# A change to a kernel

A Trainium2 kernel in raw Bass. Each change is traced through the code before it is run; then its result is given, and at the end why.

## The inputs

From the reference program:

~~~python
kernel_name = 'mk_decoder_preln_d1_seqx_r4_7b2e3e'
~~~

The reference program's inputs, by name, type and shape:

~~~text
x: float32 [4, 512, 512]
ctx_512: float32 [4, 1601, 128]
L0_attn_wq: float32 [512, 512]
L0_attn_bq: float32 [512]
L0_attn_wk: float32 [512, 512]
L0_attn_bk: float32 [512]
L0_attn_wv: float32 [512, 512]
L0_attn_bv: float32 [512]
L0_attn_wo: float32 [512, 512]
L0_attn_bo: float32 [512]
L0_xattn_Wq: float32 [512, 512]
L0_xattn_Wkv_expand: float32 [1024, 128]
L0_xattn_Wout: float32 [512, 512]
L0_ffn_proj1: float32 [2048, 512]
L0_ffn_proj1_bias: float32 [2048]
L0_ffn_proj2: float32 [512, 2048]
L0_ffn_proj2_bias: float32 [512]
L0_ffn_gate_w: float32 [512, 8]
~~~

## The kernel

This version passes the check below. Parts that the changes do not touch are left out, as marked.

~~~python
from contextlib import ExitStack
import concourse.bass as bass
from concourse import mybir
F32 = mybir.dt.float32
F32R = mybir.dt.float32r
BF16 = mybir.dt.bfloat16
ALU = mybir.AluOpType
ACT = mybir.ActivationFunctionType
AX = mybir.AxisListType
P = 128
BATCH = 4
SEQ = 512
DIM = 512
HEAD = 32
LATENT = 128
HIDDEN = 2048
KT = DIM // P
GROUPS = 4
HPG = 4
SELF, CROSS, FFN = 0, 1, 2
WQ, WK, WV, WO = range(4)
WKV2, WO2, WQ2 = 0, 1, 2
CTX_SLICE = 2
CHUNKS = HIDDEN // P
CHUNK = 2 * DIM
CHUNK_ORDER = [6, 7, 4, 5, 0, 1, 2, 3] + list(range(8, CHUNKS))
STACK = 3 * HEAD
SCALE = float(HEAD) ** -0.5
EPS = 1e-5
MASKED = -1e30
SCORES_AT = (0.0, 0.045)
MAX_AT = (0.08, 0.043)
VALUES_AFTER, SUMS_AFTER = 0.08, 0.12
K_AT = ((0.0, 0.16), (0.0, 0.2), (0.05, 0.4), (0.0, 0.2))
V_HERE_AT = ((0.16, 0.25), (0.25, 0.34))
V_NEXT_AT = ((0.25, 0.5), (0.5, 0.76))
OUT_AT = (0.36, 0.80)
STATS_AT = (0.1, 0.25, 0.4, 0.55)
AGGREGATE_AT = 0.65
NORMED_AT = (0.9, 0.95)
NORM_AT = (0.3, 0.42, 0.56, 0.70)
TURN_MAX_AT = 0.82
DIVIDE_AT = 0.83
Q_AT = (0.84, 1.0)
RAW_AT = (0.25, 0.09)
OUTPUT_AT = 0.1
LAG = 0.04
EARLY = 6
SMALL = 5
DMA = 16
LAST = 2 * BATCH - 1
STACKED = 4 * DMA
STORED = 2 * DMA
MAXED = 2 * DMA
def decoder_layer(nc, x, ctxT, wT, bq, bk, bv, bo, wq2T, wkv2T, wo2T, p1T, b1, p2T, b2, out, scratch):
    x_t = x.rearrange("b (t p) n -> b p t n", p=P)
    out_t = out.rearrange("b (t p) n -> b p t n", p=P)
    ctx = ExitStack()
    with ctx:
        def sem(name):
            return ctx.enter_context(nc.semaphore(name))
        def sb(name, shape, dt, scope=ctx):
            return scope.enter_context(nc.sbuf_tensor(name, shape, dt))
        x_res = sb("x_res", [P, BATCH * KT, DIM], F32)
        xn = sb("xn", [P, 2, DIM], F32)
        xTH = sb("xTH", [P, KT, SEQ], F32R)
        xTL = sb("xTL", [P, KT, SEQ], F32R)
        raw = sb("raw", [P, CHUNK], F32)
        ident = sb("ident", [P, P], F32)
        ones = sb("ones", [P, HEAD], F32)
        identb = sb("identb", [P, P], BF16)
        mask_qk = sb("mask_qk", [P, P], BF16)
        mask_kq = sb("mask_kq", [P, P], BF16)
        stats = sb("stats", [P, KT, 6], F32)
        mv = sb("mv", [P, KT, 2], F32)
        veps = sb("veps", [P, KT], F32)
        rstd = sb("rstd", [P, KT], F32)
        mhalf = sb("mhalf", [P, KT], F32)
        spare = sb("spare", [P, 1], F32)
        epsc = sb("epsc", [P, KT], F32)
        b1c = sb("b1c", [P, CHUNKS], F32)
        bqc = sb("bqc", [P, GROUPS], F32)
        bkc = sb("bkc", [P, GROUPS], F32)
        m_cols = sb("m_cols", [P, HPG * KT], F32)
        attn = ExitStack()
        WH = sb("WH", [P, 4, KT, DIM], F32R, attn)
        stackQ = sb("stackQ", [P, 2, HPG, SEQ], F32R, attn)
        stackK = sb("stackK", [P, 2, HPG, SEQ], F32R, attn)
        WL = sb("WL", [P, 4, KT, DIM], F32R, attn)
        PT = sb("PT", [P, 8, SEQ], F32, attn)
        oTH = sb("oTH", [P, GROUPS, SEQ], F32R, attn)
        oTL = sb("oTL", [P, GROUPS, SEQ], F32R, attn)
        stage = sb("stage", [P, 2, SEQ], F32R, attn)
        m_row = sb("m_row", [HPG * KT, 2, P], F32R, attn)
        V = sb("V", [P, KT, DIM], F32, attn)
        oT = sb("oT", [P, SEQ], F32, attn)
        bv_b = sb("bv_b", [P, DIM], F32, attn)
        bo_b = sb("bo_b", [P, DIM], F32, attn)
        attn.close()
        ffn = ExitStack()
        FH = sb("FH", [P, CHUNKS, CHUNK], F32R, ffn)
        FL = sb("FL", [P, CHUNKS, CHUNK], F32R, ffn)
        hid = sb("hid", [P, 2, SEQ], F32, ffn)
        hidH = sb("hidH", [P, 2, SEQ], F32R, ffn)
        hidL = sb("hidL", [P, 2, SEQ], F32R, ffn)
        b2_b = sb("b2_b", [P, DIM], F32, ffn)
        raw2 = sb("raw2", [P, CHUNK], F32, ffn)
        ffn.close()
        stH, stL = stage[:, 0, :], stage[:, 1, :]
        PS = ctx.enter_context(nc.psum_tensor("PS", [P, 8, 512], F32))
        S_BANK, T_BANK, O_BANK, R_BANK, G_BANK = 0, 2, 4, 5, 6
        ACC_BANK, H_BANK = 0, 4
        x_loaded = sem("x_loaded")
        x_rest_loaded = sem("x_rest_loaded")
        stored = [sem("q_stored"), sem("k_stored")]
        small_loaded = sem("small_loaded")
        w_loaded = [sem(f"w_loaded{m}") for m in range(4)]
        consts = sem("consts")
        wH_ready = sem("wH_ready")
        w_ready = sem("w_ready")
        raw_loaded = [sem("raw_loaded0"), sem("raw_loaded1")]
        raw_high = sem("raw_high")
        raw_split = sem("raw_split")
        spare_done = sem("spare_done")
        stats_done = sem("stats_done")
        mv_done = sem("mv_done")
        veps_done = sem("veps_done")
        rstd_done = sem("rstd_done")
        xn_done = sem("xn_done")
        bo_added = sem("bo_added")
        g_full = sem("g_full")
        g_high = sem("g_high")
        g_done = sem("g_done")
        stack_in = [sem("stack_in0"), sem("stack_in1")]
        m_high = sem("m_high")
        m_in = [sem("m_in0"), sem("m_in1")]
        s_full = sem("s_full")
        s_done = sem("s_done")
        t_full = sem("t_full")
        p_ready = sem("p_ready")
        p_used = sem("p_used")
        r_done = sem("r_done")
        o_done = sem("o_done")
        oH_done = sem("oH_done")
        oL_done = sem("oL_done")
        fw_loaded = [sem("fw_loaded0"), sem("fw_loaded1")]
        fwH_ready = sem("fwH_ready")
        fw_ready = sem("fw_ready")
        f_full = sem("f_full")
        f_high = sem("f_high")
        f_done = sem("f_done")
        h_full = sem("h_full")
        h_gelu = sem("h_gelu")
        h_high = sem("h_high")
        h_ready = sem("h_ready")
        h_used = sem("h_used")
        y_done = sem("y_done")
        b2_loaded = sem("b2_loaded")
        b2_added = sem("b2_added")
        out_stored = sem("out_stored")
        def use(b, k):
            if isinstance(b, int) and b < 0:
                return {10: 0, 11: 1, 12: 2, 13: 3, 15: 4, 16: 5, 18: 6, 19: 7, 22: 8, 23: 9, 20: 10, 21: 11}[k]
            if isinstance(b, int) and b == 0 and k < 3:
                return 12 + k
            if isinstance(b, int) and b == LAST and k > 9:
                return LAST * 24 + 8 + {10: 10, 11: 11, 12: 12, 13: 13, 14: 14, 17: 15}[k]
            if isinstance(b, int) and b > LAST:
                return LAST * 24 + 8 + 16 + (k - 3)
            return b * 24 + (8 + k)
        def bank(k, b):
            return G_BANK + (use(b, k) if isinstance(b, int) else 8 + k) % 2
        def use_xT(b, t):
            return b - 1, 10 + t
        def use_Q(b, g):
            return [(b - 1, 15), (b - 1, 18), (b - 1, 23), (b, 8)][g]
        def use_K(b, g):
            return [(b - 1, 16), (b - 1, 19), (b, 0), (b, 9)][g]
        def use_m(b, g):
            return [(b - 1, 22), (b, 7), (b, 14), (b, 17)][g]
        def use_V(b, t):
            return [(b - 1, 20), (b - 1, 21), (b, 1), (b, 2)][t]
        def use_Wo(b, t):
            return b + 1, 3 + t
        def units(b, g):
            return b * GROUPS + g
        def high_count(b, k):
            return b * 12 + (9 + {0: 1, 8: 2, 9: 3, 10: 4, 11: 5, 12: 6, 13: 7, 15: 8, 16: 9, 18: 10, 19: 11, 23: 12}[k])
        def G(n):
            return PS[:, bank(n[1], n[0]), :]
        def F(t):
            return PS[:, G_BANK + t % 2, :]
        def residual(row):
            return x_res[:, bass.ds(row, 1), :].rearrange("p o n -> p (o n)")
        def H(b, i):
            return PS[:, (ACC_BANK if isinstance(b, int) and b == 0 and i < 2 else H_BANK) + i % 2, :]
        def fraw(i):
            return (raw, raw2)[i % 2][:, :]
        def preceding(b, g):
            return (b, g - 1) if g else (b - 1, GROUPS - 1)
        def following(b, g, d):
            return (b, g + d) if g + d < GROUPS else (b + 1, g + d - GROUPS)
        def batches(eng, slot):
            def batch(b, layer, after):
                for g in range(GROUPS):
                    slot(b, g, layer, after)
            batch(0, SELF, SELF)
            with eng.Fori(1, BATCH - 1) as b:
                batch(b, SELF, SELF)
            batch(BATCH - 1, SELF, CROSS)
            batch(BATCH, CROSS, CROSS)
            with eng.Fori(BATCH + 1, LAST) as b:
                batch(b, CROSS, CROSS)
            batch(LAST, CROSS, FFN)
        def layers_ahead(g, layer, after):
            return [layer if g + d < GROUPS else after if after != FFN else None for d in (1, 2, 3)]
        def has_before(b):
            return not (isinstance(b, int) and b == 0)
        def spread(kind, window, n, tile=0):
            first, last = window
            return [(first + (last - first) * i / n, kind, tile, i) for i in range(n)]
        def pe_order(b, g, layer, after):
            layer1, layer2, layer3 = layers_ahead(g, layer, after)
            work = []
            for j in range(HPG * KT):
                at = SCORES_AT[0] + j * SCORES_AT[1]
                work.append((at, "scores", j // HPG, j % HPG))
                if j % HPG == HPG - 1:
                    work += [(at + VALUES_AFTER, "values", j // HPG, 0), (at + SUMS_AFTER, "sums", j // HPG, 0)]
                if layer1 is not None:
                    work.append((MAX_AT[0] + j * MAX_AT[1], "max", j // KT, j % KT))
            if layer1 is not None:
                work.append((TURN_MAX_AT, "turn_max", 0, 0))
            if layer2 is not None:
                work += spread("K", K_AT[g], KT if layer2 == SELF else 1)
            if layer3 is not None:
                work += spread("Q", Q_AT, KT)
            if g == 0:
                for t in range(2):
                    work += spread("V", V_HERE_AT[t], KT if layer == SELF else 1, 2 + t)
                if has_before(b):
                    for t in range(KT):
                        step = (OUT_AT[1] - OUT_AT[0]) / KT
                        work += spread("out", (OUT_AT[0] + t * step, OUT_AT[0] + (t + 1) * step), GROUPS, t)
            if g == 1:
                work += [(NORM_AT[t], "norm", t, 0) for t in range(KT)]
            if g == GROUPS - 1 and after != FFN:
                for t in range(2):
                    work += spread("V'", V_NEXT_AT[t], KT if after == SELF else 1, t)
            return sorted(work, key=lambda piece: piece[0])
        def queries(layer, k):
            return k * P if layer == CROSS else 0
        def keys(layer, q):
            return (q + 1) * P if layer == CROSS else SEQ
        def half(n):
            return raw[:, n % 2 * DIM:n % 2 * DIM + DIM]
        RAW = []
        for k in range(KT):
            RAW.append(((BATCH - 1, 1), [(half(k), wq2T[k * P:(k + 1) * P, :])],
                        WH[:, WQ2, k, :], WL[:, WQ2, k, :], use(*use_V(BATCH - 1, 3)) + 1))
        for k in range(2):
            RAW.append(((BATCH - 1, 1), [(half(k), wkv2T[:, k * DIM:(k + 1) * DIM])],
                        WH[:, WKV2, k, :], WL[:, WKV2, k, :], use(*use_Q(BATCH - 1, 3)) + 1))
        RAW.append(((BATCH - 1, 1), [(half(0), ctxT[0, :, 0:SEQ])],
                    WH[:, 0, CTX_SLICE, :], WL[:, 0, CTX_SLICE, :], use(*use_Q(BATCH - 1, 3)) + 1))
        FIRST_CTX = len(RAW)
        for k in range(KT):
            RAW.append(((BATCH - 1, 2), [(half(k + 1), wo2T[k * P:(k + 1) * P, :])],
                        WH[:, WO2, k, :], WL[:, WO2, k, :], use(*use_K(BATCH - 1, 3)) + 1))
        CTX_FROM = len(RAW)
        CTX_OFFSET = CTX_FROM - BATCH
        def raws_of(b, g, layer, after):
            found = [(n if n < CTX_FROM else n + BATCH - 1, src, high, low, free)
                     for n, (at, src, high, low, free) in enumerate(RAW)
                     if isinstance(b, int) and at == (b, g)]
            if g == 1 and layer == CROSS and after == CROSS:
                src = ctxT[bass.ds(b + (1 - BATCH), 1), :, 0:SEQ].rearrange("o p n -> (o p) n")
                found = [(b + CTX_OFFSET, [(half(0), src)], WH[:, 0, CTX_SLICE, :], WL[:, 0, CTX_SLICE, :],
                          use(*use_K(b, GROUPS - 1)) + 1)]
            return found
        def chunk_loads(i, buf):
            j = CHUNK_ORDER[i]
            return [(buf[:, 0:DIM].rearrange("p (k n) -> p k n", k=KT),
                     p1T.rearrange("(k p) n -> p k n", p=P)[:, :, j * P:(j + 1) * P]),
                    (buf[:, DIM:CHUNK], p2T[j * P:(j + 1) * P, :])]
        for i in range(EARLY):
            free = use(*(use_Wo(BATCH - 1, 3), use_Q(LAST, 3), use_K(LAST, 3))[i // 2])
            RAW.append(((LAST, i // 2), chunk_loads(i, raw),
                        FH[:, CHUNK_ORDER[i], :], FL[:, CHUNK_ORDER[i], :], free + 1))
        RAW_TOTAL = len(RAW) + BATCH - 1
        def raw_arrival(n):
            if not (isinstance(n, int) and (n < CTX_FROM or n >= CTX_FROM + BATCH - 1)):
                return raw_loaded[0], n * DMA + (-CTX_FROM + (CTX_FROM + 1) // 2 + 1) * DMA
            if n < CTX_FROM:
                return raw_loaded[n % 2], (n // 2 + 1) * DMA
            chunk = n - (RAW_TOTAL - EARLY)
            return raw_loaded[0], ((CTX_FROM + 1) // 2 + BATCH - 1 + 2 * (chunk + 1)) * DMA
        block = ctx.enter_context(nc.Block())
        @block.sync
        def _(sp):
            sp.dma_start(x_res[:, 0:KT, :], x_t[0]).then_inc(x_loaded, DMA)
            for m, buf in ((WQ, PT[:, 0:4, :]), (WK, PT[:, 4:8, :]), (WV, V[:, :, :])):
                sp.dma_start(buf, wT[m].rearrange("(k p) n -> p k n", p=P)).then_inc(w_loaded[m], DMA)
            sp.wait_ge(w_ready, KT)
            sp.dma_start(PT[:, 0:4, :], wT[WO].rearrange("(k p) n -> p k n", p=P)).then_inc(w_loaded[WO], DMA)
            sp.dma_start(x_res[:, KT:BATCH * KT, :].rearrange("p (b t) n -> p b t n", b=BATCH - 1),
                         x.rearrange("b (t p) n -> p b t n", p=P)[:, 1:BATCH]).then_inc(x_rest_loaded, DMA)
            def store_parts(b, g, is_k):
                sp.wait_ge(g_done, use(*(use_K if is_k else use_Q)(b, g)) + 1)
                for part in range(2):
                    sp.dma_start(scratch[int(is_k), g % 2, part].rearrange("r h n -> h r n"),
                                 stage[:, part, :].bitcast(F32)).then_inc(stored[int(is_k)], DMA)
            def load_stacks(b, g):
                par = g % 2
                if not (isinstance(b, int) and b == 0 and g < 2):
                    sp.wait_ge(t_full, b * 64 + 16 * (g - 1))
                for is_k, stack in ((0, stackQ), (1, stackK)):
                    if is_k:
                        sp.wait_ge(stored[1], b * (GROUPS * STORED) + (g + 1) * STORED)
                    pair, single = (HEAD, 0) if is_k else (0, 2 * HEAD)
                    sp.dma_start(stack[pair:pair + 2 * HEAD, par, :, :].bitcast(F32),
                                 scratch[is_k, par].rearrange("s r h n -> (s r) h n")).then_inc(stack_in[par], DMA)
                    sp.dma_start(stack[single:single + HEAD, par, :, :].bitcast(F32),
                                 scratch[is_k, par, 0]).then_inc(stack_in[par], DMA)
            def store_max(b, g):
                par = g % 2
                sp.wait_ge(g_done, use(*use_m(b, g)) + 1)
                for j in range(2):
                    sp.dma_start(stackQ[STACK + j:STACK + j + 1, par, :, :].bitcast(F32).rearrange("o h n -> o (h n)"),
                                 m_row[:, j, :].bitcast(F32)).then_inc(m_in[par], DMA)
            for g in range(2):
                store_parts(0, g, False)
                store_parts(0, g, True)
                load_stacks(0, g)
            store_max(0, 0)
            store_parts(0, 2, False)
            def slot(b, g, layer, after):
                layer1, layer2, layer3 = layers_ahead(g, layer, after)
                if layer2 is not None:
                    store_parts(*following(b, g, 2), True)
                    load_stacks(*following(b, g, 2))
                if layer1 is not None:
                    store_max(*following(b, g, 1))
                if layer3 is not None:
                    store_parts(*following(b, g, 3), False)
            batches(sp, slot)
            sp.wait_ge(g_full, use(*use_Wo(LAST, KT - 1)) + 1)
            sp.dma_start(b2_b[:, :], b2).then_inc(b2_loaded, DMA)
            for i in range(EARLY, CHUNKS):
                if i == EARLY + 1:
                    sp.wait_ge(raw_split, RAW_TOTAL)
                elif i > EARLY + 1:
                    sp.wait_ge(fw_ready, i - 1 - EARLY)
                for dst, src in chunk_loads(i, fraw(i)):
                    sp.dma_start(dst, src).then_inc(fw_loaded[i % 2], DMA)
            with sp.Fori(0, BATCH) as b:
                sp.wait_ge(y_done, b * KT + KT)
                sp.dma_start(out_t[bass.ds(b, 1)].rearrange("o p t n -> (o p) t n"),
                             x_res[:, bass.ds(b * KT, KT), :]).then_inc(out_stored, DMA)
            sp.wait_ge(out_stored, DMA * BATCH)
        @block.gpsimd
        def _(pool):
            pool.memset(ident[:, :], 0.0).then_inc(consts, 1)
            pool.memset(identb[:, :], 0.0).then_inc(consts, 1)
            pool.memset(mask_qk[:, :], 0.0).then_inc(consts, 1)
            pool.memset(mask_kq[:, :], 0.0).then_inc(consts, 1)
            pool.memset(mhalf[:, :], -0.5).then_inc(consts, 1)
            pool.memset(epsc[:, :], EPS).then_inc(consts, 1)
            pool.memset(ones[:, :], 1.0).then_inc(consts, 1)
            pool.wait_ge(consts, 7)
            pool.memset(stackK[STACK:STACK + 2, :, :, :].bitcast(F32), 1.0).then_inc(consts, 1)
            pool.wait_ge(consts, 8)
            for t in (ident, identb):
                pool.affine_select(out=t[:, :], in_=t[:, :], compare_op=ALU.not_equal, fill=1.0,
                                   base=0, pattern=[[-1, P]], channel_multiplier=1).then_inc(consts, 1)
            pool.affine_select(out=mask_qk[:, :], in_=mask_qk[:, :], compare_op=ALU.is_ge, fill=MASKED,
                               base=0, pattern=[[-1, P]], channel_multiplier=1).then_inc(consts, 1)
            pool.affine_select(out=mask_kq[:, :], in_=mask_kq[:, :], compare_op=ALU.is_ge, fill=MASKED,
                               base=0, pattern=[[1, P]], channel_multiplier=-1).then_inc(consts, 1)
            def root(b):
                pool.wait_ge(mv_done, b * KT + KT)
                pool.tensor_tensor(veps[:, :], mv[:, :, 1], epsc[:, :], ALU.add).then_inc(veps_done, 1)
                pool.wait_ge(veps_done, b + 1)
                pool.tensor_tensor(rstd[:, :], veps[:, :], mhalf[:, :], ALU.pow).then_inc(rstd_done, 1)
            def add_bo(b):
                for t in range(KT):
                    pool.wait_ge(xn_done, b * KT + (t + 1))
                    tile = residual(b * KT + t)
                    pool.tensor_tensor(tile, tile, bo_b[:, :], ALU.add).then_inc(bo_added, 1)
            def pass_raws(raws):
                ahead = 2 if len(raws) > 1 and len(raws[0][1]) == 1 else 1
                def load(n, src, *_):
                    if not (isinstance(n, int) and n < ahead):
                        pool.wait_ge(raw_split, n - (ahead - 1))
                    for dst, part in src:
                        pool.dma_start(dst, part).then_inc(raw_loaded[n % 2 if ahead == 2 else 0], DMA)
                for r in raws[:ahead]:
                    load(*r)
                for i, (n, src, high, low, _) in enumerate(raws):
                    pool.wait_ge(raw_high, n + 1)
                    pool.tensor_tensor(low, src[0][0] if len(src) == 1 else raw[:, :], high.bitcast(F32),
                                       ALU.subtract).then_inc(raw_split, 1)
                    if i + ahead < len(raws):
                        load(*raws[i + ahead])
            def low_output(b, g):
                pool.wait_ge(oH_done, units(b, g) + 1)
                pool.tensor_tensor(oTL[:, g, :], oT[:, :], oTH[:, g, :].bitcast(F32),
                                   ALU.subtract).then_inc(oL_done, 1)
            root(0)
            pool.wait_ge(small_loaded, DMA * SMALL)
            add_bo(0)
            def slot(b, g, layer, after):
                if not (isinstance(b, int) and b == 0 and g == 0):
                    low_output(*preceding(b, g))
                if g == 2 and after == SELF:
                    add_bo(b + 1)
                raws = raws_of(b, g, layer, after)
                if raws:
                    pass_raws(raws)
                if g == 0:
                    root(b + 1)
            batches(pool, slot)
            low_output(2 * BATCH - 1, GROUPS - 1)
            def ffn_norm(b):
                root(b + 2 * BATCH)
                for t in range(KT):
                    pool.wait_ge(xn_done, b * KT + (2 * BATCH * KT + t + 1))
                    tile = residual(b * KT + t)
                    pool.tensor_tensor(tile, tile, b2_b[:, :], ALU.add).then_inc(b2_added, 1)
            pool.wait_ge(b2_loaded, DMA)
            for t in range(KT):
                pool.wait_ge(xn_done, 2 * BATCH * KT + t + 1)
                pool.tensor_tensor(x_res[:, t, :], x_res[:, t, :], b2_b[:, :], ALU.add).then_inc(b2_added, 1)
# ... lines 434 to 436 left out
        def _(act):
            for dst, src in ((bqc[:, :], bq), (bkc[:, :], bk), (bv_b[:, :], bv), (bo_b[:, :], bo), (b1c[:, :], b1)):
                act.dma_start(dst, src).then_inc(small_loaded, DMA)
            def high_weight(m, buf):
                act.wait_ge(w_loaded[m], DMA)
                for k in range(KT):
                    nc.scalar.activation(WH[:, m, k, :], buf[:, k, :], ACT.Copy).then_inc(wH_ready, 1)
            def high_xT(b, t):
                n = use_xT(b, t)
                act.wait_ge(g_full, use(*n) + 1)
                nc.scalar.activation(xTH[:, :, t * P:(t + 1) * P],
                                     G(n).rearrange("p (k n) -> p k n", k=KT), ACT.Copy).then_inc(g_high, 1)
            def high_QK(b, g, is_k, layer):
                n = (use_K if is_k else use_Q)(b, g)
                act.wait_ge(g_full, use(*n) + 1)
                if is_k:
                    act.wait_ge(stored[0], b * (GROUPS * STORED) + (g + 1) * STORED)
                elif not (isinstance(b, int) and b == 0 and g == 0):
                    act.wait_ge(stored[1], b * (GROUPS * STORED) + g * STORED)
                if layer == SELF:
                    nc.scalar.activation(stH, G(n), ACT.Identity,
                                         bias=(bkc if is_k else bqc)[:, g:g + 1]).then_inc(g_high, 1)
                else:
                    nc.scalar.activation(stH, G(n), ACT.Copy).then_inc(g_high, 1)
            def high_output(b, g):
                act.wait_ge(o_done, units(b, g) + 1)
                if g == 0:
                    act.wait_ge(g_full, b * 24 + (8 + 7))
                nc.scalar.activation(oTH[:, g, :], oT[:, :], ACT.Copy).then_inc(oH_done, 1)
            def high_raw(n, src, high, _, free):
                act.wait_ge(g_full, free)
                act.wait_ge(*raw_arrival(n))
                nc.scalar.activation(high, src[0][0] if len(src) == 1 else raw[:, :], ACT.Copy).then_inc(raw_high, 1)
# ... lines 470 to 482 left out
            def slot(b, g, layer, after):
                layer1, layer2, layer3 = layers_ahead(g, layer, after)
                work = [piece for piece in pe_order(b, g, layer, after) if piece[1] in ("scores", "norm")]
                if layer2 is not None:
                    work.append((K_AT[g][1], "K", 0, 0))
                if layer3 is not None:
                    work.append((Q_AT[1], "Q", 0, 0))
                if not (isinstance(b, int) and b == 0 and g == 0):
                    work.append((OUTPUT_AT, "output", 0, 0))
                raws = raws_of(b, g, layer, after)
                work += [(RAW_AT[0] + i * RAW_AT[1], "raw", i, 0) for i in range(len(raws))]
# ... lines 494 to 514 left out
            def high_fT(b, t):
                act.wait_ge(f_full, b * KT + (t - (KT - 1)))
                nc.scalar.activation(xTH[:, :, t * P:(t + 1) * P],
                                     F(t).rearrange("p (k n) -> p k n", k=KT), ACT.Copy).then_inc(f_high, 1)
            def gelu(b, i):
                act.wait_ge(h_full, b * CHUNKS + (i + 1))
                if not (isinstance(b, int) and b == 0 and i < 2):
                    act.wait_ge(h_ready, b * CHUNKS + (i - 1))
                j = CHUNK_ORDER[i]
                nc.scalar.activation(hid[:, i % 2, :], H(b, i), ACT.Gelu,
                                     bias=b1c[:, j:j + 1]).then_inc(h_gelu, 1)
            def high_chunk(i):
                act.wait_ge(fw_loaded[i % 2], DMA * 2 * ((i - EARLY) // 2 + 1))
                nc.scalar.activation(FH[:, CHUNK_ORDER[i], :], fraw(i), ACT.Copy).then_inc(fwH_ready, 1)
# ... lines 529 to 544 left out
        def _(pe):
            def product(dst, wH, wL, mH, mL, first, last):
                nc.tensor.matmul(dst, wH, mH, start=first, stop=False)
                nc.tensor.matmul(dst, wH, mL, start=False, stop=False)
                return nc.tensor.matmul(dst, wL, mH, start=False, stop=last)
            def take_bank(n):
                if not (isinstance(n[0], int) and use(*n) < 2):
                    pe.wait_ge(g_done, use(*n) - 1)
            def transpose_x(b, t):
                n = use_xT(b, t)
                take_bank(n)
                pe.wait_ge(xn_done, b * KT + (t + 1))
                for k in range(KT):
                    mm = nc.tensor.transpose(G(n)[:, k * P:(k + 1) * P], xn[:, t % 2, k * P:(k + 1) * P], ident[:, :])
                mm.then_inc(g_full, 1)
# ... lines 560 to 632 left out
            def transpose_max(b, g):
                n = use_m(b, g)
                take_bank(n)
                pe.wait_ge(s_done, b * 64 + 16 * (g + 1))
                nc.tensor.transpose(G(n)[0:HPG * KT, 0:P], m_cols[:, :], ident[:, :]).then_inc(g_full, 1)
            def four_heads(dst, k, layer, lhs):
                q0 = queries(layer, k)
                for h in range(HPG):
                    mm = nc.tensor.matmul(PS[h * HEAD:(h + 1) * HEAD, dst, q0:SEQ], lhs(h),
                                          PT[:, (4 * k + h) % 8, q0:SEQ], start=k == 0, stop=k == KT - 1)
                return mm
            def weigh_values(b, g, k, layer):
                if g == 0:
                    pe.wait_ge(g_done, use(*use_V(b, k)) + 1)
                if k == 0 and not (isinstance(b, int) and b == 0 and g == 0):
                    pe.wait_ge(o_done, units(b, g))
                pe.wait_ge(p_ready, b * 64 + (16 * g + 4 * k + 4))
                four_heads(O_BANK, k, layer, lambda h: V[:, k, (g * HPG + h) * HEAD:(g * HPG + h + 1) * HEAD])
            def sum_rows(b, g, k, layer):
                four_heads(R_BANK, k, layer, lambda h: ones[:, :]).then_inc(p_used, 1)
# ... lines 653 to 669 left out
            def slot(b, g, layer, after):
# ... lines 671 to 673 left out
                for _, kind, i, j in pe_order(b, g, layer, after):
# ... lines 675 to 680 left out
                    elif kind == "max":
                        scores_for_max(*following(b, g, 1), i, j, layer1)
                    elif kind == "turn_max":
                        transpose_max(*following(b, g, 1))
                    elif kind == "K":
# ... lines 686 to 699 left out
            def transpose_f(b, t):
                if isinstance(b, int) and b == 1 and t < 2:
                    pe.wait_ge(g_done, use(*use_Wo(LAST, KT - 1)) + 1)
                else:
                    pe.wait_ge(f_done, b * KT + (t - 1 - KT))
                pe.wait_ge(xn_done, b * KT + (2 * BATCH * KT + t + 1))
                for k in range(KT):
                    mm = nc.tensor.transpose(F(t)[:, k * P:(k + 1) * P], xn[:, t % 2, k * P:(k + 1) * P], ident[:, :])
                mm.then_inc(f_full, 1)
# ... lines 709 to 724 left out
            def down(b, i):
                j = CHUNK_ORDER[i]
                pe.wait_ge(h_ready, b * CHUNKS + (i + 1))
                if i == 0 and isinstance(b, int) and b == 0:
                    pe.wait_ge(h_gelu, 2)
                elif i == 0:
                    pe.wait_ge(y_done, b * KT)
                for t in range(KT):
                    rows = slice(t * P, (t + 1) * P)
                    mm = product(PS[:, ACC_BANK + t, :], hidH[:, i % 2, rows], hidL[:, i % 2, rows],
                                 FH[:, j, DIM:CHUNK], FL[:, j, DIM:CHUNK], i == 0, i == CHUNKS - 1)
                mm.then_inc(h_used, 1)
# ... lines 737 to 761 left out
        def _(dve):
            def low_weight(m, buf, k):
                dve.wait_ge(wH_ready, m * KT + k + 1)
                nc.vector.tensor_tensor(WL[:, m, k, :], buf[:, k, :], WH[:, m, k, :].bitcast(F32),
                                        ALU.subtract).then_inc(w_ready, 1)
            def row_of(b, layer):
                return b * KT - layer * BATCH * KT
            def norm_stats(t, first_row):
                nc.vector.bn_stats(stats[:, t, :], residual(first_row + t)).then_inc(stats_done, 1)
            def norm_aggregate(b):
                dve.wait_ge(stats_done, b * KT + KT)
                nc.vector.memset(spare[:, :], 0.0).then_inc(spare_done, 1)
                for t in range(KT):
                    nc.vector.bn_aggr(mv[:, t, :], stats[:, t, :]).then_inc(mv_done, 1)
            def norm_moments(b, first_row):
                for t in range(KT):
                    norm_stats(t, first_row)
                norm_aggregate(b)
            def normed(b, t, first_row):
                if t == 0:
                    dve.wait_ge(rstd_done, b + 1)
                nc.vector.tensor_scalar(xn[:, t % 2, :], residual(first_row + t), mv[:, t, 0:1], rstd[:, t:t + 1],
                                        ALU.subtract, ALU.mult).then_inc(xn_done, 1)
            def low_xT(b, t):
                n = use_xT(b, t)
                dve.wait_ge(g_high, high_count(*n))
                nc.vector.tensor_tensor(xTL[:, :, t * P:(t + 1) * P], G(n).rearrange("p (k n) -> p k n", k=KT),
                                        xTH[:, :, t * P:(t + 1) * P].bitcast(F32), ALU.subtract).then_inc(g_done, 1)
            def low_QK(b, g, is_k, layer):
                n = (use_K if is_k else use_Q)(b, g)
                dve.wait_ge(g_high, high_count(*n))
                if layer == SELF:
                    nc.vector.scalar_tensor_tensor(out=stL, in0=G(n), scalar=(bkc if is_k else bqc)[:, g:g + 1],
                                                   in1=stH.bitcast(F32), op0=ALU.add,
                                                   op1=ALU.subtract).then_inc(g_done, 1)
                else:
                    nc.vector.tensor_tensor(stL, G(n), stH.bitcast(F32), ALU.subtract).then_inc(g_done, 1)
            def take_V(b, t, layer):
                n = use_V(b, t)
                dve.wait_ge(g_full, use(*n) + 1)
                if layer == SELF:
                    nc.vector.tensor_tensor(V[:, t, :], G(n), bv_b[:, :], ALU.add).then_inc(g_done, 1)
                else:
                    nc.vector.tensor_copy(V[:, t, :], G(n)).then_inc(g_done, 1)
            def add_residual(b, t, layer):
                n = use_Wo(b, t)
                dve.wait_ge(g_full, use(*n) + 1)
                if layer == SELF:
                    dve.wait_ge(bo_added, b * KT + (t + 1))
                tile = residual(row_of(b, layer) + t)
                nc.vector.tensor_tensor(tile, tile, G(n), ALU.add).then_inc(g_done, 1)
            def maximum(b, g, h, q, layer):
                dve.wait_ge(s_full, b * 64 + (16 * g + 4 * h + q + 1))
                nc.vector.tensor_reduce(m_cols[:, h * KT + q:h * KT + q + 1],
                                        PS[:, S_BANK + q % 2, 0:keys(layer, q)], AX.X, ALU.max).then_inc(s_done, 1)
            def take_max(b, g):
                n = use_m(b, g)
                dve.wait_ge(g_full, use(*n) + 1)
                if not (isinstance(b, int) and b == 0 and g == 0):
                    pb, pg = preceding(b, g)
                    dve.wait_ge(m_in[pg % 2], pb * (2 * MAXED) + MAXED * (pg // 2 + 1))
                rows = G(n)[0:HPG * KT, 0:P]
                nc.vector.tensor_scalar(m_row[:, 0, :], rows, -1.0, None, ALU.mult).then_inc(m_high, 1)
                dve.wait_ge(m_high, units(b, g) + 1)
                nc.vector.scalar_tensor_tensor(out=m_row[:, 1, :], in0=rows, scalar=-1.0,
                                               in1=m_row[:, 0, :].bitcast(F32), op0=ALU.mult,
                                               op1=ALU.subtract).then_inc(g_done, 1)
            def divide(b, g):
                dve.wait_ge(p_used, b * 16 + (4 * g + 4))
                if not (isinstance(b, int) and b == 0 and g == 0):
                    dve.wait_ge(oL_done, units(b, g))
                nc.vector.reciprocal(oT[:, :], PS[:, R_BANK, :]).then_inc(r_done, 1)
                dve.wait_ge(r_done, units(b, g) + 1)
                nc.vector.tensor_tensor(oT[:, :], PS[:, O_BANK, :], oT[:, :], ALU.mult).then_inc(o_done, 1)
# ... lines 836 to 865 left out
            def slot(b, g, layer, after):
                layer1, layer2, layer3 = layers_ahead(g, layer, after)
                work = [piece for piece in pe_order(b, g, layer, after) if piece[1] in ("max", "turn_max")]
                work.append((DIVIDE_AT, "divide", 0, 0))
                if layer2 is not None:
                    work.append((K_AT[g][1] + LAG, "K", 0, 0))
                if layer3 is not None:
                    work.append((Q_AT[1] + LAG, "Q", 0, 0))
                if g == 0:
                    work += [(V_HERE_AT[t][1] + LAG, "V", 2 + t, 0) for t in range(2)]
                    if has_before(b):
                        step = (OUT_AT[1] - OUT_AT[0]) / KT
                        work += [(OUT_AT[0] + (t + 1) * step, "out", t, 0) for t in range(KT)]
                    work += [(STATS_AT[t], "stats", t, 0) for t in range(KT)]
                    work.append((AGGREGATE_AT, "aggregate", 0, 0))
                    work += [(NORMED_AT[t], "normed", t, 0) for t in range(2)]
                if g == 1:
                    work += [(NORM_AT[t] + LAG, "norm", t, 0) for t in range(KT)]
                    work += [(NORM_AT[t] + LAG, "normed", t + 2, 0) for t in range(2)]
                if g == GROUPS - 1 and after != FFN:
                    work += [(V_NEXT_AT[t][1] + LAG, "V'", t, 0) for t in range(2)]
                for _, kind, i, j in sorted(work, key=lambda piece: piece[0]):
                    if kind == "max":
                        maximum(*following(b, g, 1), i, j, layer1)
                    elif kind == "turn_max":
                        take_max(*following(b, g, 1))
                    elif kind == "divide":
# ... lines 893 to 916 left out
            def low_chunk(i):
                dve.wait_ge(fwH_ready, i + 1 - EARLY)
                j = CHUNK_ORDER[i]
                nc.vector.tensor_tensor(FL[:, j, :], fraw(i), FH[:, j, :].bitcast(F32),
                                        ALU.subtract).then_inc(fw_ready, 1)
            def low_fT(b, t):
                dve.wait_ge(f_high, b * KT + (t + 1 - KT))
                nc.vector.tensor_tensor(xTL[:, :, t * P:(t + 1) * P], F(t).rearrange("p (k n) -> p k n", k=KT),
                                        xTH[:, :, t * P:(t + 1) * P].bitcast(F32), ALU.subtract).then_inc(f_done, 1)
            def split_hidden(b, i):
                dve.wait_ge(h_gelu, b * CHUNKS + (i + 1))
                if not (isinstance(b, int) and b == 0 and i < 2):
                    dve.wait_ge(h_used, b * CHUNKS + (i - 1))
                nc.vector.tensor_copy(hidH[:, i % 2, :], hid[:, i % 2, :]).then_inc(h_high, 1)
                dve.wait_ge(h_high, b * CHUNKS + (i + 1))
                nc.vector.tensor_tensor(hidL[:, i % 2, :], hid[:, i % 2, :], hidH[:, i % 2, :].bitcast(F32),
                                        ALU.subtract).then_inc(h_ready, 1)
            def norm_first(b):
                for t in (0, 1):
                    normed(b + 2 * BATCH, t, b * KT)
            def norm_transposed(b):
                for t in range(KT):
                    low_fT(b, t)
                    if t < 2:
                        normed(b + 2 * BATCH, t + 2, b * KT)
            def take_out(b):
                dve.wait_ge(h_used, b * CHUNKS + CHUNKS)
                for t in range(KT):
                    dve.wait_ge(b2_added, b * KT + (t + 1))
                    tile = residual(b * KT + t)
                    nc.vector.tensor_tensor(tile, tile, PS[:, ACC_BANK + t, :], ALU.add).then_inc(y_done, 1)
# ... lines 948 to 966 left out
_WEIGHTS = ("L0_attn_wq", "L0_attn_wk", "L0_attn_wv", "L0_attn_wo")
def kernel(**inputs):
# ... lines 969 to 971 left out
    def rows(name):
        return np.ascontiguousarray(np.broadcast_to(np.asarray(inputs[name]), (P, DIM)))
    def columns(name):
        return np.ascontiguousarray(np.asarray(inputs[name]).reshape(-1, P).T)
    def turned(name):
        return np.ascontiguousarray(np.swapaxes(np.asarray(inputs[name]), -1, -2))
# ... lines 978 to 994 left out
    args = [nc.dram_tensor(n, a.shape, mybir.dt.from_np(a.dtype), kind="ExternalInput").ap() for n, a in arrays.items()]
    out = nc.dram_tensor("out", (BATCH, SEQ, DIM), F32, kind="ExternalOutput").ap()
    scratch = nc.dram_tensor("scratch", (2, 2, 2, HEAD, HPG, SEQ), F32, kind="Internal").ap()
# ... lines 998 to 1001 left out
~~~

## The check

Each version is built for the chip and then run in the instruction-level simulator with its race detector on. The run must end, and the outputs must be finite and agree with the reference within bounds. A version can fail by a data race, a semaphore race, a deadlock, NaN or inf, wrong values, a read of memory that it has not written, or a refusal by the build. The simulator fills memory that was never written with NaN and refuses most reads of bytes that still belong to an earlier tile. The race detector takes semaphore waits and drains, with what follows from them, as order. Queue order serves between TensorE's matmuls and transposes, except in the row-tile case below; on another engine it does not order a compute instruction's write after an earlier compute instruction's read, whatever the distance. It also counts as data races, when nothing orders them, two engines on one PSUM bank and 32-partition quadrant, reads included; two matmuls from different row tiles of one tiling mode into one bank and quadrant; and two Pool instructions in which different Q7 cores both read or both write the same 16 partitions, the cores being counted from each operand's start partition. A wait on an engine's compute instruction covers its earlier compute instructions. Most reads of SBUF or PSUM bytes last written under another tensor's name are refused, padding included.

## Change 1, to the kernel above

~~~diff
--- before.py
+++ after.py
@@ -29,21 +29,21 @@
 EPS = 1e-5
 MASKED = -1e30
 SCORES_AT = (0.0, 0.045)
-MAX_AT = (0.08, 0.043)
+MAX_AT = (0.03, 0.042)
 VALUES_AFTER, SUMS_AFTER = 0.08, 0.12
 K_AT = ((0.0, 0.16), (0.0, 0.2), (0.05, 0.4), (0.0, 0.2))
 V_HERE_AT = ((0.16, 0.25), (0.25, 0.34))
-V_NEXT_AT = ((0.25, 0.5), (0.5, 0.76))
-OUT_AT = (0.36, 0.80)
+V_NEXT_AT = ((0.25, 0.46), (0.46, 0.68))
+OUT_AT = (0.36, 0.78)
 STATS_AT = (0.1, 0.25, 0.4, 0.55)
 AGGREGATE_AT = 0.65
 NORMED_AT = (0.9, 0.95)
-NORM_AT = (0.3, 0.42, 0.56, 0.70)
-TURN_MAX_AT = 0.82
+NORM_AT = (0.28, 0.40, 0.52, 0.64)
+TURN_MAX_AT = (0.80, 0.72, 0.72, 0.72)
 DIVIDE_AT = 0.83
 Q_AT = (0.84, 1.0)
 RAW_AT = (0.25, 0.09)
-OUTPUT_AT = 0.1
+OUTPUT_AT = 0.2
 LAG = 0.04
 EARLY = 6
 SMALL = 5
@@ -230,7 +230,7 @@
                 if layer1 is not None:
                     work.append((MAX_AT[0] + j * MAX_AT[1], "max", j // KT, j % KT))
             if layer1 is not None:
-                work.append((TURN_MAX_AT, "turn_max", 0, 0))
+                work.append((TURN_MAX_AT[g], "turn_max", 0, 0))
             if layer2 is not None:
                 work += spread("K", K_AT[g], KT if layer2 == SELF else 1)
             if layer3 is not None:
~~~

### Trace

1. Hunks in order.
- `MAX_AT` (0.08, 0.043) -> (0.03, 0.042): moves "max" in the PE and DVE orders (S banks 0/1, `s_full`, `s_done`, `m_cols`).
- `V_NEXT_AT` -> ((0.25, 0.46), (0.46, 0.68)): "V'" pieces (G banks 6/7, uses k=20, 21, `g_full`, `g_done`, V tiles 0 and 1).
- `OUT_AT` -> (0.36, 0.78): "out" pieces, k=3..6.
- `NORM_AT` -> (0.28, 0.40, 0.52, 0.64): transposes k=10..13, `xn`, xTH/xTL.
- `TURN_MAX_AT` -> (0.80, 0.72, 0.72, 0.72): k=7, 14, 17, 22, `m_row`.
- `OUTPUT_AT` 0.1 -> 0.2: ACT's `high_output`.
- `pe_order` indexes `TURN_MAX_AT[g]`. The DVE filters the same list, so both engines get the tuple value. No operand or shape changes.

2. Invariant of the G banks. `bank` takes `use % 2`. `take_bank` waits `g_done >= use - 1`, so the PE may fill use u once uses 0..u-2 are consumed. This identifies a particular release only if the consumer increments `g_done` in use order. Both the PE order and the DVE order must therefore follow k.

3. PE order in g=0: K 0..0.12 (k=0), V at 0.16 and 0.25 (k=1, 2), out with step 0.105 from 0.36, the last tile ending before 0.78 (k=3..6), turn_max 0.80 (k=7), Q from 0.84 (k=8). In order.
g=1: K to 0.15 (k=9), norm 0.28..0.64 (k=10..13), turn 0.72 (k=14), Q 0.84 (k=15). In order.
g=2: K 0.05..0.4 (k=16), turn 0.72 (k=17), Q (k=18). In order.
g=3: K (k=19), V' from 0.25 and 0.46, last piece 0.46+0.22*3/4 = 0.625 (k=20, 21), turn 0.72 (k=22), Q 0.84 (k=23). In order.

4. Max pieces: j=15 is at 0.03+15*0.042 = 0.66, before 0.72 and 0.80. Does `transpose_max` still follow all sixteen? Yes; it also waits `s_done >= b*64 + 16*(g+1)`. Can the next unit's maxima overwrite `m_cols` too early? `maximum` waits `s_full`, raised by a PE matmul issued after the transpose. The Trainium skill's TensorE page says matmuls start and complete in program order, so that closes. `scores_for_max` is partly left out, so its stack wait at the earlier 0.03 is not visible; its position is still in the slot after `load_stacks` was due.

5. Stacks on the sync engine: in slot g, `load_stacks` for g+2 waits `t_full` to the end of unit g. The PE issues those scores by 0.675 and they need `m_in` of unit g, stored from the previous slot. `store_max` for g+1 follows it and needs the turn at 0.72 (0.80 in g=0). No cycle comes from the move.

6. `OUTPUT_AT` = 0.2: `high_output` of the preceding unit waits `o_done` from the previous slot's divide. PE "out" starts at 0.36, and the divide at 0.83 waits `oL_done`, `units(b, g)`, which follows this output in the same slot. The g=0 case waits `g_full >= b*24 + 15`, all four Wo tiles, and is issued in slot g=1. Closed against a cycle.

7. DVE order, g=0: K 0.20 (k=0), V 0.29 and 0.38 (k=1, 2), out 0.465, 0.57, 0.675, 0.78 (k=3..6), turn 0.80 (k=7), Q 1.04 (k=8). Correct. The nearest pair, 0.78 and 0.80, stays apart.
g=1: K 0.24, norm 0.32, 0.44, 0.56, 0.68, turn 0.72, Q 1.04. Correct. `normed` of t+2 ties with norm t and stays after it, because the norm pieces were appended first.
g=2: K 0.44, turn 0.72, Q. Correct.

8. DVE order, g=3: K 0.24 (k=19), V' t=0 at 0.46+0.04 = 0.50 (k=20), V' t=1 at 0.68+0.04, turn at 0.72 (k=22). Which comes first? In doubles 0.68+0.04 rounds to 0.7200000000000001, above 0.72. Even with an exact tie, the turn_max piece is first in `work` and the sort is stable. So `take_max` (use 22) now precedes `take_V` of t=1 (use 21). Before, they were at 0.80 and 0.82.

9. Does the swap deadlock? At b=0, from k=3 up, use k=n is 8+n: V' t=0 is 28, V' t=1 is 29, the turn is 30, Q(1,2) is 31. The PE fills 30 after `g_done >= 29`, which means uses 0..28 taken. Use 29 is not required. `take_max` waits `g_full >= 31` and gets it. No hang.

10. What does the PE then take? `take_max` ends with `.then_inc(g_done, 1)`, moving the count 29 -> 30, while use 29 is still unread in bank 6+29%2 = 7. Q is use 31, also bank 7. Its `take_bank` condition is `g_done >= 30`, which `take_max` alone meets. The DVE's next work is `take_V`: `tensor_tensor(V[:, t, :], G(n), bv_b[:, :], ALU.add)`, reading bank 7. The Q matmul can write bank 7 at the same time or before it.

11. Could another wait order them? Between the turn and Q the PE has values at 0.755 and sums at 0.795, waiting `p_ready`. Unit 3 also passes `o_done` at its k=0 for the previous unit, before this point. None follows `take_V`. The body of `project_QK` is left out; its bank wait is the one `take_bank` prints, and a wait on inputs (weights, xT) is met earlier than V' t=1. The divide at 0.83 comes after `take_V`, but Q does not need it.

12. The later reader of V tile 1: `weigh_values` waits `g_done >= 30`, which `take_max` could meet alone. `store_max` of (1,0), however, waits `g_done >= 31`, then `m_in`, scores and `p_ready` follow, so V itself is ordered. Only the bank reuse is open. In the loops, k=21 and k=23 both give `(8+k)%2` = 1, so each such slot g=3 repeats it. The final FFN slot has no V' or Q.

13. Weighing. Build and deadlock show nothing. The first fault is at b=0, g=3: the PE's Q projection writes bank 7 with no order against the DVE's read of V' t=1. The PSUM page warns that a TensorE write and a VectorE read on one bank and quadrant collide. Wrong V values could follow on some timings, but the unordered pair exists on every schedule. The forecast is a data race, with the unseen `project_QK` the only reservation.

Verdict before the run: it fails with a data race (chance of passing: 4 in 100).

### Result

The version failed with a data race.

~~~text
PsumBankConflict: PSUM bank conflict (core 0): PE WRITE(PS) and the earlier DVE READ(PS) both use PSUM bank 7, partitions 0-31, and nothing orders them: the earlier instruction is DVE instruction #164 and engine PE is only synchronized with DVE instructions through #163.
Prior Instruction I-9254 : DVE TensorTensor wait:S[g_full]>=30 out=[dt.float32@V_set+512:[[2048, 128], [1, 512]]] in=[dt.float32@PS_set+3584:[[4096, 128], [1, 512]], dt.float32@bv_b_set:[[512, 128], [1, 512]]] op=AluOpType.add  update:S[g_done]++1
Current Instruction I-3605 :  PE Matmult wait:S[g_done]>=30 out=[dt.float32@PS_set+3584:[[4096, 128], [1, 512]]] in=[dt.float32r@xTH_set:[[2048, 128], [1, 512]], dt.float32r@WH_set+256:[[8192, 128], [1, 128]]] start_tensor_calc=True stop_tensor_calc=False tile_size=(128, 128) tile_position=(0, 0) 
~~~

## Trying a fix

Steps 8 and 10 found it: the DVE read waiting `g_full` >= 30 is V' tile 1 in bank 7, and the PE matmul's `g_done` >= 30 is met by `take_max`. Use 21 must precede use 22 again; delaying only slot 3's turn suffices.

~~~diff
--- before.py
+++ after.py
@@ -40,5 +40,5 @@
 NORMED_AT = (0.9, 0.95)
 NORM_AT = (0.28, 0.40, 0.52, 0.64)
-TURN_MAX_AT = (0.80, 0.72, 0.72, 0.72)
+TURN_MAX_AT = (0.80, 0.72, 0.72, 0.73)
 DIVIDE_AT = 0.83
 Q_AT = (0.84, 1.0)
~~~

At 0.73 the turn sorts after the DVE's V' tile 1 at 0.7200000000000001, so a count of 30 implies that bank 7 was read. On the PE, 0.73 still lies between the last score at 0.675 and the values at 0.755, so its order stays. The other slots already follow use order. Left-out waits that depend on the earlier maxima, or on the later `high_output`, are the remaining risk; the printed waits show no cycle. Chance of passing: 88 in 100.

The patched version passed the check.

The pass confirms the use order: a slot-3 turn at 0.73 lets `take_V` release use 29 before `take_max` releases use 30. It is a cure and adds no wait; the patched version was not run on a chip. It gives up 0.01 of that slot's earlier turn. Dropping `LAG` from the DVE's "V'" key would restore the order too (not run). The other moved constants were not tested alone.

## Why change 1 failed

The deciding rule is the code's count: `take_bank` waits `g_done >= use - 1`, which proves that the bank's last use was read only if DVE releases the uses in order. Before the change 0.80 stood before 0.82. That such a pair conflicts is from the message and the PSUM page. A chip has no other order here either, and the matmul may overwrite V's source (not run).

The trace in hindsight. Steps 8 and 10 decided it: the rounded sum puts the V' read behind the turn, and the count then frees the bank too early. Step 11 rested on the left-out `project_QK`; the message shows a matmul with weights of group 2, as in Q(1,2), held only by the count, which settles that. Step 4 left the stack wait in `scores_for_max` open; the patched version keeps the new `MAX_AT` and passes, so the simulator found no fault there. No second fault showed.

To carry over. When a schedule table moves pieces that share rotating banks guarded by one count, recompute the consumer's order with its added lag, ties and float rounding included, and check that it releases the uses in the producer's order.
